# A change to a kernel

A Trainium2 kernel in raw Bass. Each change is traced through the code before it is run; then its result is given, and at the end why.

## The inputs

From the reference program:

~~~python
kernel_name = 'mk_adj_resnorm_d4_adj_r2_82d9f9'
~~~

The reference program's inputs, by name, type and shape:

~~~text
x: float32 [4096, 64]
adj: float32 [4096, 4096]
L0_gnn_weight: float32 [64, 64]
L0_gnn_bias: float32 [64]
L1_gnn_W1: float32 [64, 64]
L1_gnn_wih1: float32 [192, 64]
L1_gnn_whh1: float32 [192, 64]
L1_gnn_bih1: float32 [192]
L1_gnn_bhh1: float32 [192]
L1_gnn_W2: float32 [64, 64]
L1_gnn_wih2: float32 [192, 64]
L1_gnn_whh2: float32 [192, 64]
L1_gnn_bih2: float32 [192]
L1_gnn_bhh2: float32 [192]
L2_gnn_W: float32 [64, 64]
L3_gnn_W: float32 [64, 128]
~~~

## The kernel

This version passes the check below.

~~~python
from contextlib import ExitStack
import concourse.bass as bass
from concourse import mybir
N, D = 4096, 64
P = 128
JB = N // P
GC = 512
G = N // GC
B = GC // P
Q = G // 2
JP = JB // 2
NLOAD = 16
MAX_NEIGH = 100
STEP = 128
KEEP = 127 * STEP
CUT = KEEP - MAX_NEIGH * STEP
SCALE = 256.0
GATE = 4096.0
EPS = 1e-5
LAYERS = 5
EARLY = JB - 2 * B
ALU = mybir.AluOpType
ACT = mybir.ActivationFunctionType
AX = mybir.AxisListType.X
F32, F16, BF16 = mybir.dt.float32, mybir.dt.float16, mybir.dt.bfloat16
FP8, I16 = mybir.dt.float8e4, mybir.dt.int16
def build(nc, a):
    with ExitStack() as ctx:
        def sb(name, shape, dt=F32):
            return ctx.enter_context(nc.sbuf_tensor(name, shape, dt))
        def ps(name, shape):
            return ctx.enter_context(nc.psum_tensor(name, shape, F32))
        def sem(name):
            return ctx.enter_context(nc.semaphore(name))
        adjT = sb("adjT", [P, Q, JB, 2 * GC], FP8)
        x16 = sb("x16", [P, N], F16)
        m = sb("m", [P, 2, GC])
        m16 = sb("m16", [P, 2, GC], F16)
        xrow = sb("xrow", [P, JB, D])
        hrow = sb("hrow", [P, JB, D])
        S = [sb(f"S{i}", [P, JB, 2 * D], F16) for i in range(2)]
        wgt = sb("wgt", [P, 2, 2, GC], I16)
        yT = sb("yT", [P, 2, GC])
        rz0 = sb("rz", [P, B, 2 * D])
        rz = [rz0[:, :, :], wgt[:, 0, :, :].rearrange("p t c -> p (t c)").bitcast(F32).rearrange("p (b d) -> p b d", b=B)]
        nn = sb("nn", [P, B, D])
        t1 = sb("t1", [P, B, D])
        t2 = sb("t2", [P, B, D])
        ts = sb("ts", [P, B, D])
        z = sb("z", [P, B, D])
        zc = sb("zc", [P, B, D])
        sq = sb("sq", [P, B, D])
        stat = sb("stat", [P, 3, 2 * B])
        rstd = sb("rstd", [P, 2 * B])
        mhalf = sb("mhalf", [P, JB])
        ones = sb("ones", [P, GC], BF16)
        cutw = sb("cutw", [P, P], BF16)
        degsum = sb("degsum", [P, JB])
        deg1 = sb("deg1", [P, JB])
        rdeg = sb("rdeg", [P, JB])
        scaleb = sb("scaleb", [P, B])
        dinv = sb("dinv", [P, JB])
        dinvS = sb("dinvS", [P, JB])
        consts = sb("consts", [P, 3 * P])
        tri = sb("tri", [P, P], BF16)
        fix = sb("fix", [P, P], BF16)
        eye8 = sb("eye8", [P, P], FP8)
        w_y = sb("w_y", [P, 4 * D])
        raw = m[:, :, :].rearrange("p i c -> p (i c)")
        w_i, w_h = [raw[:, 6 * D * i:6 * D * (i + 1)].rearrange("p (l c) -> p l c", l=2) for i in range(2)]
        w_m = t1[:, :, :].rearrange("p b d -> p (b d)").rearrange("p (l c) -> p l c", l=2)
        wx16 = sb("wx16", [P, 2, 2, 3 * D], F16)
        wm16 = sb("wm16", [P, 2, 2, 3 * D], F16)
        gate1 = sb("gate1", [34, P], BF16)
        brow = rz0[0:2, :, :].rearrange("p b d -> p (b d)").rearrange("p (l c) -> p l c", l=2)
        b16 = sb("b16", [34, 2, 4 * D], F16)
        w_a16 = sb("w_a16", [P, 2, D], F16)
        bias0 = sb("bias0", [P, D])
        identity = consts[:, 2 * P:3 * P]
        Y = [ps(f"Y{c}", [P, GC]) for c in range(2)]
        both = ps("both", [P, 2, B, 4 * D])
        gates = [both[:, c, :, :] for c in range(2)]
        V = [both[:, 1, 2 * c:2 * c + 2, :].rearrange("p b d -> p (b d)") for c in range(2)]
        turn = [ps(f"turn{c}", [P, GC]) for c in range(2)]
        def rowsum(odd, half):
            return gates[odd][:, 2 * half, :].rearrange("p (b d) -> p b d", d=D)
        wide = [hrow[:, 2 * B * i:2 * B * (i + 1), :] for i in range(3)]
        picked = [rz0[:, :, :], hrow[:, 6 * B:8 * B, :].rearrange("p b d -> p (b d)").rearrange("p (b c) -> p b c", c=P)]
        load = [sem(f"load{i}") for i in range(NLOAD)]
        small_in = sem("small_in")
        gate_zero = sem("gate_zero")
        gate_in = sem("gate_in")
        gate_prod = sem("gate_prod")
        gate_const = sem("gate_const")
        x_in = [sem(f"x_in{g}") for g in range(G)]
        tri_in = sem("tri_in")
        consts_in = sem("consts_in")
        const_ready = sem("const_ready")
        bias_added = sem("bias_added")
        v_done = [sem(f"v_done{c}") for c in range(2)]
        w_ready = [sem(f"w_ready{c}") for c in range(2)]
        v_total = [sem(f"v_total{c}") for c in range(2)]
        deg_picked = [sem(f"deg_picked{c}") for c in range(2)]
        deg_in = sem("deg_in")
        deg_step = sem("deg_step")
        dinv_pow = sem("dinv_pow")
        dinv_ready = sem("dinv_ready")
        y_done = sem("y_done")
        y_half = sem("y_half")
        m_hi = sem("m_hi")
        m_ready = sem("m_ready")
        y0_out = [sem(f"y0_out{c}") for c in range(2)]
        y_out = sem("y_out")
        combined = sem("combined")
        sums_read = sem("sums_read")
        rz_ready = sem("rz_ready")
        n_in = sem("n_in")
        n_ready = sem("n_ready")
        chain = sem("chain")
        var_ready = sem("var_ready")
        rstd_ready = sem("rstd_ready")
        rows0_ready = sem("rows0_ready")
        rows_ready = sem("rows_ready")
        turned = sem("turned")
        xT_ready = sem("xT_ready")
        hi_ready = sem("hi_ready")
        t_ready = sem("t_ready")
        s_ready = sem("s_ready")
        stored = sem("stored")
        UNITS = [[(g * B, B) for g in range(G)] for _ in range(LAYERS)]
        UNITS[-1][-1:] = [(JB - B, B // 2), (JB - B // 2, B // 2)]
        def adj_tile(q, jb, c):
            return adjT[:, q, jb, c * GC:(c + 1) * GC]
        TURNS = {1: 0, 2: G, 4: 2 * G}
        SMALL = 16 * 9
        GATES = 16 * 20
        CONSTS = 11
        block = ctx.enter_context(nc.Block())
        @block.sync
        def _(sp):
            for g in range(G - 1, -1, -1):
                blk = slice(g * B, (g + 1) * B)
                sp.dma_start(xrow[:, blk, :], a["xrow"][:, blk, :]).then_inc(x_in[g], 16)
            sp.dma_start(bias0[:, :], a["bias"].to_broadcast([P, D])).then_inc(small_in, 16)
            for half in range(2):
                rows = slice(half * D, (half + 1) * D)
                sp.dma_start(w_y[rows, 0:D], a["L2W"]).then_inc(small_in, 16)
                sp.dma_start(w_y[rows, D:2 * D], a["L3WT"][D:2 * D, :]).then_inc(small_in, 16)
                sp.dma_start(w_y[rows, 2 * D:3 * D], a["L3WT"][0:D, :]).then_inc(small_in, 16)
                sp.dma_start(w_y[rows, 3 * D:4 * D], a["w0"]).then_inc(small_in, 16)
            for l in range(2):
                for half in range(2):
                    rows = slice(half * D, (half + 1) * D)
                    sp.dma_start(w_m[0:D, l, rows], a[f"W{l + 1}T"]).then_inc(gate_in, 16)
                    sp.dma_start(w_h[rows, l, 0:D], a[f"whh{l + 1}T"][:, 2 * D:3 * D]).then_inc(gate_in, 16)
                    sp.dma_start(w_h[rows, l, D:3 * D], a[f"whh{l + 1}T"][:, 0:2 * D]).then_inc(gate_in, 16)
                sp.dma_start(w_i[0:D, l, :], a[f"wih{l + 1}T"]).then_inc(gate_in, 16)
            sp.wait_ge(gate_zero, 2)
            for l in range(2):
                bih, bhh = a[f"bih{l + 1}"], a[f"bhh{l + 1}"]
                sp.dma_start(brow[0:1, l, D:4 * D], bih).then_inc(gate_in, 16)
                sp.dma_start(brow[1:2, l, 0:D], bhh[:, 2 * D:3 * D]).then_inc(gate_in, 16)
                sp.dma_start(brow[1:2, l, D:3 * D], bhh[:, 0:2 * D]).then_inc(gate_in, 16)
            for u, (b0, nb) in enumerate(UNITS[-1]):
                sp.wait_ge(rows_ready, 3 * G + u + 1)
                sp.dma_start(a["out"][:, b0:b0 + nb, :], xrow[:, b0:b0 + nb, :]).then_inc(stored, 16)
            sp.wait_ge(stored, 16 * len(UNITS[-1]))
        @block.gpsimd
        def _(pool):
            def root(n, blocks):
                pool.wait_ge(var_ready, n + 1)
                nc.gpsimd.tensor_tensor(rstd[:, 0:blocks], stat[:, 2, 0:blocks], mhalf[:, 0:blocks], ALU.pow)\
                    .then_inc(rstd_ready, 1)
            def split_rows(layer, g):
                blk = slice(g * B, (g + 1) * B)
                pool.wait_ge(rows_ready, (layer - 1) * G + g + 1)
                scale = dinvS[:, blk] if layer == 2 else scaleb[:, 0:B]
                pool.wait_ge(s_ready, (layer + 1) * G + g)
                rows = hrow if layer == 1 else xrow
                nc.gpsimd.tensor_tensor(ts[:, :, :], rows[:, blk, :], scale[:, :, None].to_broadcast([P, B, D]), ALU.mult)\
                    .then_inc(t_ready, 1)
                pool.wait_ge(t_ready, (layer - 1) * G + g + 1)
                pool.wait_ge(hi_ready, (layer - 1) * G + g + 1)
                s = S[(layer + 1) % 2][:, blk, :]
                nc.gpsimd.tensor_tensor(s[:, :, D:2 * D], ts[:, :, :], s[:, :, 0:D], ALU.subtract).then_inc(s_ready, 1)
            for q in range(Q):
                for n in range(JP):
                    i = q * JP + n
                    if i >= NLOAD:
                        pool.wait_ge(load[i % NLOAD], 16 * (i // NLOAD))
                    jp = JP - 1 - n
                    pool.dma_start(adjT[:, q, 2 * jp:2 * jp + 2, :], a["adjT"][q, jp]).then_inc(load[i % NLOAD], 16)
                    if i == 6:
                        pool.wait_ge(const_ready, CONSTS)
                        pool.wait_ge(small_in, SMALL)
                        pool.wait_ge(s_ready, G)
                        nc.gpsimd.tensor_tensor(xrow[:, :, :], xrow[:, :, :],
                                                bias0[:, None, :].to_broadcast([P, JB, D]), ALU.add).then_inc(bias_added, 1)
                    if q >= 2 and n == 13:
                        root(q - 2, 2 * B)
            root(Q - 2, 2 * B)
            root(Q - 1, 2 * B)
            pool.wait_ge(deg_step, 1)
            nc.gpsimd.tensor_tensor(dinv[:, :], deg1[:, :], mhalf[:, :], ALU.pow).then_inc(dinv_pow, 1)
            def m_lo(e):
                pool.wait_ge(s_ready, 3 * G + max(e - 2 * G - 1, 0))
                pool.wait_ge(m_hi, e - G + 1)
                nc.gpsimd.tensor_tensor(m16[0:D, e % 2, :], m[D:P, e % 2, :], m16[D:P, e % 2, :], ALU.subtract)\
                    .then_inc(m_ready, 1)
                pool.wait_ge(m_ready, e - G + 1)
            for g in range(G):
                split_rows(1, g)
            pool.wait_ge(dinv_ready, 2)
            for layer in (2, 3, 4):
                if layer == 2:
                    m_lo(2 * G)
                    m_lo(2 * G + 1)
                for g, (_, nb) in enumerate(UNITS[layer]):
                    if layer == 2 and 1 <= g < G - 2:
                        m_lo(2 * G + g + 1)
                    root(Q + (layer - 2) * G + g, nb)
                    if layer < 4:
                        split_rows(layer, g)
        @block.scalar
        def _(act):
            act.dma_start(consts[:, 0:P], a["consts"][:, 0:P]).then_inc(tri_in, 16)
            act.dma_start(consts[:, P:3 * P], a["consts"][:, P:3 * P]).then_inc(consts_in, 16)
            def take_y(layer, g):
                e = layer * G + g
                act.wait_ge(y_done, e + 1)
                if layer == 0:
                    if g >= 2:
                        act.wait_ge(combined, g - 1)
                    nc.scalar.activation(yT[:, 0, :], Y[0][:, :], ACT.Copy).then_inc(y0_out[0], 1)
                    return
                act.wait_ge(combined, e - 1)
                nb = UNITS[layer][g][1]
                if layer in (1, 2):
                    nc.scalar.activation(yT[D:P, e % 2, :], Y[e % 2][0:D, :], ACT.Copy, scale=1.0 / SCALE).then_inc(y_half, 1)
                    act.wait_ge(y_out, e - G + 1)
                    nc.scalar.activation(m16[D:P, e % 2, :], m[D:P, e % 2, :], ACT.Copy).then_inc(m_hi, 1)
                else:
                    nc.scalar.activation(yT[:, e % 2, 0:nb * P], Y[e % 2][:, 0:nb * P], ACT.Copy).then_inc(y_out, 1)
            def take_xT(layer, g):
                act.wait_ge(turned, TURNS[layer] + g + 1)
                nc.scalar.activation(x16[:, g * GC:(g + 1) * GC], turn[g % 2][:, :], ACT.Copy).then_inc(xT_ready, 1)
            def hi_of_rows(layer, g):
                blk = slice(g * B, (g + 1) * B)
                hi = S[(layer + 1) % 2][:, blk, 0:D]
                if layer == 2:
                    act.wait_ge(t_ready, G + g + 1)
                    nc.scalar.activation(hi, ts[:, :, :], ACT.Copy).then_inc(hi_ready, 1)
                else:
                    act.wait_ge(rows_ready, (layer - 1) * G + g + 1)
                    rows = hrow if layer == 1 else xrow
                    nc.scalar.activation(hi, rows[:, blk, :], ACT.Copy, scale=SCALE).then_inc(hi_ready, 1)
            for q in range(Q):
                for t in range(JB):
                    for c in range(2):
                        act.wait_ge(v_done[c], q * JB + t + 1)
                        nc.scalar.activation(wgt[:, c, t % 2, :], V[c][:, :], ACT.Relu).then_inc(w_ready[c], 1)
                take_y(0, 2 * q)
            def gate(layer, g):
                e = layer * G + g
                act.wait_ge(combined, e + 1)
                if e > G + 1:
                    act.wait_ge(rows_ready, e - G - 1)
                nc.scalar.activation(rz[g % 2], gates[g % 2][:, :, D:3 * D], ACT.Sigmoid, scale=1.0 / GATE)\
                    .then_inc(rz_ready, 1)
            def new(layer, g):
                act.wait_ge(n_in, (layer - 1) * G + g + 1)
                nc.scalar.activation(nn[:, :, :], t2[:, :, :], ACT.Tanh).then_inc(n_ready, 1)
            for layer in range(1, LAYERS):
                units = len(UNITS[layer])
                if layer in TURNS:
                    take_xT(layer, 0)
                    take_xT(layer, 1)
                take_y(layer, 0)
                take_y(layer, 1)
                for g in range(units):
                    if layer in (1, 2):
                        gate(layer, g)
                        if g >= 1:
                            hi_of_rows(layer, g - 1)
                        new(layer, g)
                    if 1 <= g < G - 1 and layer in TURNS:
                        take_xT(layer, g + 1)
                    if 1 <= g < units - 1:
                        take_y(layer, g + 1)
                    if layer == 3:
                        hi_of_rows(layer, g)
                if layer in (1, 2):
                    hi_of_rows(layer, G - 1)
        @block.vector
        def _(dve):
            steps = [0]
            def did(ins):
                steps[0] += 1
                ins.then_inc(chain, 1)
            def after():
                dve.wait_ge(chain, steps[0])
            def norm(n, z, zc, sq, dst, ready):
                blocks = z.shape[1]
                after()
                did(nc.vector.tensor_reduce(stat[:, 0, 0:blocks], z, AX, ALU.add))
                after()
                did(nc.vector.scalar_tensor_tensor(out=zc, in0=stat[:, 0, 0:blocks, None].to_broadcast([P, blocks, D]),
                                                   scalar=-1.0 / D, in1=z, op0=ALU.mult, op1=ALU.add))
                after()
                did(nc.vector.tensor_tensor(sq, zc, zc, ALU.mult))
                after()
                did(nc.vector.tensor_reduce(stat[:, 1, 0:blocks], sq, AX, ALU.add))
                after()
                nc.vector.tensor_scalar(stat[:, 2, 0:blocks], stat[:, 1, 0:blocks], 1.0 / D, EPS, ALU.mult, ALU.add)\
                    .then_inc(var_ready, 1)
                dve.wait_ge(rstd_ready, n + 1)
                nc.vector.tensor_tensor(dst, zc, rstd[:, 0:blocks, None].to_broadcast([P, blocks, D]), ALU.mult)\
                    .then_inc(ready, 1)
            def take_y(layer, g):
                e = layer * G + g
                if layer == 0:
                    dve.wait_ge(y_done, e + 1)
                    if g >= 2:
                        dve.wait_ge(combined, g - 1)
                    nc.vector.tensor_copy(yT[:, 1, :], Y[1][:, :]).then_inc(y0_out[1], 1)
                else:
                    dve.wait_ge(y_half, e - G + 1)
                    nc.vector.scalar_tensor_tensor(out=m[D:P, e % 2, :], in0=Y[e % 2][D:P, :], scalar=1.0 / SCALE,
                                                   in1=yT[D:P, e % 2, :], op0=ALU.mult, op1=ALU.add).then_inc(y_out, 1)
            def m_lo(e):
                dve.wait_ge(m_hi, e - G + 1)
                nc.vector.tensor_tensor(m16[0:D, e % 2, :], m[D:P, e % 2, :], m16[D:P, e % 2, :], ALU.subtract)\
                    .then_inc(m_ready, 1)
            def rows0(q):
                pair = xrow[:, 2 * q * B:(2 * q + 2) * B, :]
                if q == 0:
                    dve.wait_ge(bias_added, 1)
                dve.wait_ge(combined, 2 * q + 2)
                did(nc.vector.tensor_tensor(wide[0].rearrange("p (c b) d -> p c (b d)", c=2), gates[0][:, 0:4:2, :],
                                            pair.rearrange("p (c b) d -> p c (b d)", c=2), ALU.add))
                norm(q, wide[0], wide[1], wide[2], pair, rows0_ready)
            def pick_degree(q, c):
                dve.wait_ge(v_total[c], q + 1)
                if q >= 1:
                    dve.wait_ge(deg_in, 2 * q)
                nc.vector.tensor_tensor(picked[c], V[c][:, :].rearrange("p (b c) -> p b c", c=P),
                                        identity[:, None, :].to_broadcast([P, B, P]), ALU.mult)\
                    .then_inc(deg_picked[c], 1)
            def sum_degree(q):
                for c in range(2):
                    e = 2 * q + c
                    dve.wait_ge(deg_picked[c], q + 1)
                    nc.vector.tensor_reduce(degsum[:, e * B:(e + 1) * B], picked[c], AX, ALU.add).then_inc(deg_in, 1)
            def split_rows0(q):
                blk = slice(2 * q * B, (2 * q + 2) * B)
                dve.wait_ge(rows0_ready, q + 1)
                did(nc.vector.tensor_scalar(S[1][:, blk, 0:D], xrow[:, blk, :], SCALE, None, ALU.mult))
                after()
                nc.vector.scalar_tensor_tensor(out=S[1][:, blk, D:2 * D], in0=xrow[:, blk, :], scalar=SCALE,
                                               in1=S[1][:, blk, 0:D], op0=ALU.mult, op1=ALU.subtract).then_inc(s_ready, 2)
            nc.vector.memset(cutw[:, :], -float(CUT) / P).then_inc(const_ready, 1)
            nc.vector.memset(ones[:, :], 1.0).then_inc(const_ready, 1)
            nc.vector.memset(brow[:, :, :], 0.0).then_inc(gate_zero, 1)
            dve.wait_ge(tri_in, 16)
            nc.vector.tensor_copy(tri[:, :], consts[:, 0:P]).then_inc(const_ready, 1)
            dve.wait_ge(consts_in, 16)
            nc.vector.tensor_copy(fix[:, :], consts[:, P:2 * P]).then_inc(const_ready, 1)
            for g in range(G - 1, -1, -1):
                blk = slice(g * B, (g + 1) * B)
                dve.wait_ge(x_in[g], 16)
                did(nc.vector.tensor_scalar(S[0][:, blk, 0:D], xrow[:, blk, :], SCALE, None, ALU.mult))
                after()
                nc.vector.scalar_tensor_tensor(out=S[0][:, blk, D:2 * D], in0=xrow[:, blk, :], scalar=SCALE,
                                               in1=S[0][:, blk, 0:D], op0=ALU.mult, op1=ALU.subtract).then_inc(s_ready, 1)
                if g == G - 1:
                    nc.vector.memset(b16[:, :, :], 0.0).then_inc(gate_zero, 1)
                    nc.vector.memset(mhalf[:, :], -0.5).then_inc(const_ready, 1)
                    nc.vector.memset(scaleb[:, :], SCALE).then_inc(const_ready, 1)
                    nc.vector.memset(gate1[:, :], GATE).then_inc(const_ready, 1)
                    nc.vector.tensor_copy(eye8[:, :], consts[:, 2 * P:3 * P], saturate=False).then_inc(const_ready, 1)
            dve.wait_ge(small_in, SMALL)
            nc.vector.tensor_scalar(w_y[:, 0:2 * D], w_y[:, 0:2 * D], 1.0 / SCALE, None, ALU.mult).then_inc(const_ready, 1)
            did(nc.vector.tensor_scalar(w_a16[:, 0, :], w_y[:, 2 * D:3 * D], SCALE, None, ALU.mult))
            after()
            nc.vector.scalar_tensor_tensor(out=w_a16[:, 1, :], in0=w_y[:, 2 * D:3 * D], scalar=SCALE, in1=w_a16[:, 0, :],
                                           op0=ALU.mult, op1=ALU.subtract).then_inc(const_ready, 1)
            nc.vector.tensor_scalar(w_y[:, 3 * D:4 * D], w_y[:, 3 * D:4 * D], 2.0 ** (127 - MAX_NEIGH) / SCALE, None,
                                    ALU.mult).then_inc(const_ready, 1)
            dve.wait_ge(gate_in, GATES)
            did(nc.vector.tensor_scalar(wx16[:, :, 0, :], w_h, GATE / SCALE, None, ALU.mult))
            after()
            nc.vector.scalar_tensor_tensor(out=wx16[:, :, 1, :], in0=w_h, scalar=GATE / SCALE, in1=wx16[:, :, 0, :],
                                           op0=ALU.mult, op1=ALU.subtract).then_inc(gate_const, 1)
            nc.vector.tensor_copy(b16[0:2, :, :], brow[:, :, :]).then_inc(gate_const, 1)
            dve.wait_ge(gate_const, 2)
            nc.vector.tensor_tensor(b16[32:34, :, :], brow[:, :, :], b16[0:2, :, :], ALU.subtract).then_inc(gate_const, 1)
            dve.wait_ge(gate_const, 3)
            for q in range(Q):
                if q == Q - 1:
                    rows0(q - 1)
                    split_rows0(q - 1)
                pick_degree(q, 0)
                pick_degree(q, 1)
                take_y(0, 2 * q + 1)
                if q == 0:
                    dve.wait_ge(gate_prod, 2)
                    prod = gates[0][:, 0:4:2, 0:3 * D]
                    did(nc.vector.tensor_scalar(wm16[:, :, 0, :], prod, GATE, None, ALU.mult))
                    after()
                    nc.vector.scalar_tensor_tensor(out=wm16[:, :, 1, :], in0=prod, scalar=GATE, in1=wm16[:, :, 0, :],
                                                   op0=ALU.mult, op1=ALU.subtract).then_inc(gate_const, 1)
                if q < Q - 1:
                    sum_degree(q)
                if 1 <= q < Q - 1:
                    rows0(q - 1)
                    split_rows0(q - 1)
            rows0(Q - 1)
            split_rows0(Q - 1)
            def degrees():
                sum_degree(Q - 1)
                dve.wait_ge(deg_in, G)
                nc.vector.tensor_scalar(deg1[:, :], degsum[:, :], -1.0 / STEP, 1.0 - CUT / STEP, ALU.mult, ALU.add)\
                    .then_inc(deg_step, 1)
                dve.wait_ge(deg_step, 1)
                nc.vector.reciprocal(rdeg[:, :], deg1[:, :]).then_inc(dinv_ready, 1)
            def gated(layer, g, old):
                e = layer * G + g
                dve.wait_ge(rz_ready, e - G + 1)
                did(nc.vector.scalar_tensor_tensor(out=t1[:, :, :], in0=gates[g % 2][:, :, 0:D], scalar=1.0 / GATE,
                                                   in1=rz[g % 2][:, :, 0:D], op0=ALU.mult, op1=ALU.mult))
                after()
                nc.vector.scalar_tensor_tensor(out=t2[:, :, :], in0=gates[g % 2][:, :, 3 * D:4 * D], scalar=1.0 / GATE,
                                               in1=t1[:, :, :], op0=ALU.mult, op1=ALU.add).then_inc(n_in, 1)
                dve.wait_ge(n_ready, e - G + 1)
                did(nc.vector.tensor_tensor(t1[:, :, :], old, nn[:, :, :], ALU.subtract))
                after()
                did(nc.vector.tensor_tensor(t2[:, :, :], t1[:, :, :], rz[g % 2][:, :, D:2 * D], ALU.mult))
                after()
                did(nc.vector.tensor_tensor(z[:, :, :], t2[:, :, :], nn[:, :, :], ALU.add))
                after()
            degrees()
            for layer in range(1, LAYERS):
                if layer == 2:
                    dve.wait_ge(dinv_pow, 1)
                    nc.vector.tensor_scalar(dinvS[:, :], dinv[:, :], SCALE, None, ALU.mult).then_inc(dinv_ready, 1)
                    dve.wait_ge(dinv_ready, 2)
                for g, (b0, nb) in enumerate(UNITS[layer]):
                    e = layer * G + g
                    blk = slice(b0, b0 + nb)
                    if layer in (1, 2) and g == 0:
                        take_y(layer, 0)
                        if layer == 1:
                            m_lo(e)
                        take_y(layer, 1)
                        if layer == 1:
                            m_lo(e + 1)
                    if layer == 1:
                        gated(1, g, xrow[:, blk, :])
                        nc.vector.tensor_scalar(hrow[:, blk, :], z[:, :, :], 0.0, None, ALU.max).then_inc(rows_ready, 1)
                        if 1 <= g < G - 1:
                            take_y(1, g + 1)
                            m_lo(e + 1)
                        continue
                    if layer == 2:
                        gated(2, g, hrow[:, blk, :])
                        did(nc.vector.scalar_tensor_tensor(out=z[:, :, :], in0=z[:, :, :], scalar=0.0,
                                                           in1=xrow[:, blk, :], op0=ALU.max, op1=ALU.add))
                        if 1 <= g < G - 1:
                            take_y(2, g + 1)
                            if g == G - 2:
                                m_lo(e + 1)
                    if layer == 3:
                        dve.wait_ge(combined, e + 1)
                        nc.vector.tensor_tensor(t2[:, :, :], rowsum(g % 2, 0),
                                                dinv[:, blk, None].to_broadcast([P, B, D]), ALU.mult).then_inc(sums_read, 1)
                        dve.wait_ge(sums_read, g + 1)
                        did(nc.vector.tensor_tensor(z[:, :, :], t2[:, :, :], xrow[:, blk, :], ALU.add))
                    if layer == 4:
                        dve.wait_ge(combined, e + 1)
                        did(nc.vector.tensor_tensor(t2[:, 0:nb, :], rowsum(g % 2, 0)[:, 0:nb, :],
                                                    rdeg[:, blk, None].to_broadcast([P, nb, D]), ALU.mult))
                        after()
                        nc.vector.scalar_tensor_tensor(out=t1[:, 0:nb, :], in0=rowsum(g % 2, 1)[:, 0:nb, :],
                                                       scalar=SCALE ** -2, in1=t2[:, 0:nb, :], op0=ALU.mult,
                                                       op1=ALU.add).then_inc(sums_read, 1)
                        dve.wait_ge(sums_read, G + g + 1)
                        did(nc.vector.tensor_tensor(z[:, 0:nb, :], t1[:, 0:nb, :], xrow[:, blk, :], ALU.add))
                    norm(Q + (layer - 2) * G + g, z[:, 0:nb, :], zc[:, 0:nb, :], sq[:, 0:nb, :], xrow[:, blk, :], rows_ready)
        @block.tensor
        def _(pe):
            def transpose_features(layer, g):
                n = TURNS[layer] + g
                if n >= 2:
                    pe.wait_ge(xT_ready, n - 1)
                if g < 2:
                    pe.wait_ge(s_ready, layer * G + g + 1)
                for b in range(B):
                    mm = nc.tensor.matmul(turn[g % 2][:, b * P:(b + 1) * P], S[layer % 2][:, g * B + b, :], eye8[:, :],
                                          start=True, stop=True)
                mm.then_inc(turned, 1)
            def combine(layer, g):
                e = layer * G + g
                if layer == 0:
                    pe.wait_ge(y0_out[g % 2], g // 2 + 1)
                    if g >= 2:
                        pe.wait_ge(rows0_ready, g // 2)
                elif layer in (1, 2):
                    pe.wait_ge(m_ready, e - G + 1)
                else:
                    pe.wait_ge(y_out, e - G + 1)
                if layer in (1, 2, 4):
                    pe.wait_ge(xT_ready, TURNS[layer] + min(g + 1, G))
                if layer == 1 and g == 0:
                    pe.wait_ge(rows0_ready, Q)
                elif layer == 1 and g == 1:
                    pe.wait_ge(deg_picked[0], Q)
                    pe.wait_ge(deg_picked[1], Q)
                elif layer in (1, 2):
                    pe.wait_ge(n_in, e - G - 1)
                elif layer == 3 and g < 2:
                    pe.wait_ge(n_in, 2 * G - 1 + g)
                elif layer >= 3:
                    pe.wait_ge(sums_read, e - 3 * G - 1)
                b0, nb = UNITS[layer][g]
                for b in range(nb):
                    c0 = (b0 + b) * P
                    y = yT[:, g % 2, b * P:(b + 1) * P]
                    if layer == 0:
                        mm = nc.tensor.matmul(rowsum(0, g % 2)[:, b, :], y, w_y[:, 3 * D:4 * D], start=True, stop=True)
                    if layer in (1, 2):
                        l, to = layer - 1, gates[g % 2][:, b, :]
                        nc.tensor.matmul(to, gate1[:, :], b16[:, l, :], start=True, stop=True)
                        for part in range(2):
                            nc.tensor.matmul(to[:, 0:3 * D], x16[:, c0:c0 + P], wx16[:, l, part, :], start=False,
                                             stop=True, skip_group_check=True)
                        for part in range(2):
                            mm = nc.tensor.matmul(to[:, D:4 * D], m16[:, g % 2, b * P:(b + 1) * P], wm16[:, l, part, :],
                                                  start=False, stop=True, skip_group_check=True)
                    if layer == 3:
                        mm = nc.tensor.matmul(rowsum(g % 2, 0)[:, b, :], y, w_y[:, 0:D], start=True, stop=True)
                    if layer == 4:
                        nc.tensor.matmul(rowsum(g % 2, 0)[:, b, :], y, w_y[:, D:2 * D], start=True, stop=True)
                        own = rowsum(g % 2, 1)[:, b, :]
                        for part in range(2):
                            mm = nc.tensor.matmul(own, x16[:, c0:c0 + P], w_a16[:, part, :], start=(part == 0), stop=(part == 1))
                mm.then_inc(combined, 1)
            def weigh(q, t, c):
                if t == 0 and q >= 1:
                    pe.wait_ge(y0_out[c], q)
                jb = JB - 1 - t
                if q == 0 and t % B == 0:
                    pe.wait_ge(s_ready, t // B + 1)
                mm = nc.tensor.matmul(Y[c][:, :], S[0][:, jb, :], wgt[:, c, t % 2, :].bitcast(BF16),
                                      start=(t == 0), stop=(t == JB - 1), skip_group_check=True)
                if t == JB - 1:
                    mm.then_inc(y_done, 1)
            pe.wait_ge(const_ready, 2)
            for _ in range(6):
                nc.tensor.matmul(V[0][:, :], cutw[:, :], ones[:, :], start=True, stop=True)
            pe.wait_ge(const_ready, 3)
            for q in range(Q):
                for t in range(JB):
                    jb = JB - 1 - t
                    if t % 2 == 0:
                        i = q * JP + t // 2
                        pe.wait_ge(load[i % NLOAD], 16 * (i // NLOAD + 1))
                    for c in range(2):
                        if t == 0:
                            if q >= 1:
                                pe.wait_ge(deg_picked[c], q)
                            nc.tensor.matmul(V[c][:, :], cutw[:, :], ones[:, :], start=True, stop=False,
                                             skip_group_check=True)
                        else:
                            if q == 0 and t == 1:
                                pe.wait_ge(const_ready, 4)
                            pe.wait_ge(w_ready[c], q * JB + t)
                            nc.tensor.matmul(V[c][:, :], fix[:, :], adj_tile(q, jb + 1, c), start=False, stop=False,
                                             skip_group_check=True)
                        nc.tensor.matmul(V[c][:, :], tri[:, :], adj_tile(q, jb, c), start=False, stop=False,
                                         skip_group_check=True).then_inc(v_done[c], 1)
                        if t >= 1:
                            weigh(q, t - 1, c)
                    if q == Q - 1 and t == 6:
                        combine(0, 2 * q - 2)
                        combine(0, 2 * q - 1)
                if q == 0:
                    pe.wait_ge(gate_in, GATES)
                if q == 1:
                    pe.wait_ge(const_ready, CONSTS)
                    pe.wait_ge(gate_const, 4)
                for c in range(2):
                    if q == 0:
                        mm = nc.tensor.matmul(gates[0][:, 2 * c, 0:3 * D], w_m[0:D, c, :], w_i[0:D, c, :], start=True, stop=True)
                        mm.then_inc(gate_prod, 1)
                    elif q < Q - 1:
                        combine(0, 2 * q - 2 + c)
                    pe.wait_ge(w_ready[c], (q + 1) * JB)
                    nc.tensor.matmul(V[c][:, :], fix[:, :], adj_tile(q, 0, c), start=False, stop=True,
                                     skip_group_check=True).then_inc(v_total[c], 1)
                    weigh(q, JB - 1, c)
            def product(layer, g, first, last):
                if first == last:
                    return
                if first == 0:
                    if layer == 1 and g < 2:
                        pe.wait_ge(y0_out[g], Q)
                    else:
                        pe.wait_ge(y_out, (layer - 1) * G + g - 1)
                b0, nb = UNITS[layer][g]
                q, c0 = b0 // (2 * B), b0 % (2 * B) * P
                cols = adjT[:, q, :, c0:c0 + nb * P]
                for jb in range(first, last):
                    if g < 2 and jb % B == 0:
                        pe.wait_ge(s_ready, layer * G + jb // B + 1)
                    mm = nc.tensor.matmul(Y[g % 2][:, 0:nb * P], S[layer % 2][:, jb, :], cols[:, jb, :],
                                          start=(jb == 0), stop=(jb == JB - 1), skip_group_check=True)
                if last == JB:
                    if layer == 3:
                        for b in range(B):
                            mm = nc.tensor.matmul(Y[g % 2][:, b * P:(b + 1) * P], S[1][:, g * B + b, :], eye8[:, :],
                                                  start=False, stop=True, skip_group_check=True)
                    mm.then_inc(y_done, 1)
            def first_two(layer, a, b):
                at = 0
                for g, lo, hi in ((0, 0, EARLY), (1, 0, EARLY), (0, EARLY, JB - B), (1, EARLY, EARLY + 2),
                                  (0, JB - B, JB), (1, EARLY + 2, JB)):
                    x, y = max(a, at), min(b, at + hi - lo)
                    if x < y:
                        product(layer, g, lo + x - at, lo + y - at)
                    at += hi - lo
            for layer in range(1, LAYERS):
                c, t = {1: (7, 48), 2: (16, 50), 3: (13, 50), 4: (5, 50)}[layer]
                first_two(layer, 0, c)
                if layer == 1:
                    combine(0, G - 2)
                combine(layer - 1, G - 1)
                first_two(layer, c, t)
                if layer in TURNS:
                    transpose_features(layer, 0)
                    transpose_features(layer, 1)
                first_two(layer, t, 64)
                for g in range(2, len(UNITS[layer])):
                    first = g == 2
                    if first:
                        early = {1: 12, 2: 12, 3: 4, 4: 4}[layer]
                        product(layer, g, 0, early)
                        combine(layer, 0)
                    c, t = {1: (15, 15), 2: (20, 20), 3: (6, 14), 4: (6, 14)}[layer]
                    if layer == 2 and g < 5:
                        c = {2: 20, 3: 28, 4: 24}[g]
                    elif first:
                        c = 18 if layer == 1 else 12
                    elif g >= G - 1 and layer == 4:
                        c = 10
                    t = max(c, t)
                    product(layer, g, early if first else 0, c)
                    combine(layer, g - 1)
                    product(layer, g, c, t)
                    if layer in TURNS and g < G:
                        transpose_features(layer, g)
                    product(layer, g, t, JB)
            combine(LAYERS - 1, len(UNITS[-1]) - 1)
def kernel(x, adj, L0_gnn_weight, L0_gnn_bias, L1_gnn_W1, L1_gnn_wih1, L1_gnn_whh1, L1_gnn_bih1, L1_gnn_bhh1,
           L1_gnn_W2, L1_gnn_wih2, L1_gnn_whh2, L1_gnn_bih2, L1_gnn_bhh2, L2_gnn_W, L3_gnn_W):
    import numpy as np
    import concourse.bacc as bacc
    from concourse.bass_utils import run_bass_kernel_spmd
    def flat(v):
        return np.ascontiguousarray(v)
    x, adj = np.asarray(x), np.asarray(adj)
    behind = np.tril(np.ones((P, P), np.float32), -1)
    eye = np.eye(P, dtype=np.float32)
    tri = KEEP * eye - STEP * behind
    arrays = {
        "adjT": flat(adj.reshape(Q, 2 * GC, JP, 2, P).transpose(0, 2, 4, 3, 1)).reshape(Q, JP, P, 4 * GC),
        "xrow": flat(x.reshape(JB, P, D).transpose(1, 0, 2)),
        "consts": flat(np.concatenate([tri, -STEP - tri, eye], axis=1)),
        "w0": flat(L0_gnn_weight), "bias": flat(np.asarray(L0_gnn_bias).reshape(1, D)),
        "W1T": flat(np.asarray(L1_gnn_W1).T), "W2T": flat(np.asarray(L1_gnn_W2).T),
        "wih1T": flat(np.asarray(L1_gnn_wih1).T), "wih2T": flat(np.asarray(L1_gnn_wih2).T),
        "whh1T": flat(np.asarray(L1_gnn_whh1).T), "whh2T": flat(np.asarray(L1_gnn_whh2).T),
        "bih1": flat(np.asarray(L1_gnn_bih1).reshape(1, 3 * D)), "bhh1": flat(np.asarray(L1_gnn_bhh1).reshape(1, 3 * D)),
        "bih2": flat(np.asarray(L1_gnn_bih2).reshape(1, 3 * D)), "bhh2": flat(np.asarray(L1_gnn_bhh2).reshape(1, 3 * D)),
        "L2W": flat(L2_gnn_W), "L3WT": flat(np.asarray(L3_gnn_W).T),
    }
    nc = bacc.Bacc("TRN2", target_bir_lowering=False, num_devices=1)
    aps = {n: nc.dram_tensor(f"in_{n}", v.shape, mybir.dt.from_np(v.dtype), kind="ExternalInput").ap()
           for n, v in arrays.items()}
    aps["out"] = nc.dram_tensor("out_rows", (P, JB, D), F32, kind="ExternalOutput").ap()
    build(nc, aps)
    r = run_bass_kernel_spmd(nc, [{f"in_{n}": v for n, v in arrays.items()}], core_ids=[0])
    rows = r.results[0]["out_rows"]
    return flat(rows.reshape(P, JB, D).transpose(1, 0, 2)).reshape(N, D)
~~~

## The check

Each version is built for the chip and then run in the instruction-level simulator with its race detector on. The run must end, and the outputs must be finite and agree with the reference within bounds. A version can fail by a data race, a semaphore race, a deadlock, NaN or inf, wrong values, a read of memory that it has not written, or a refusal by the build. The simulator fills memory that was never written with NaN and refuses most reads of bytes that still belong to an earlier tile. The race detector takes semaphore waits and drains, with what follows from them, as order. Queue order serves between TensorE's matmuls and transposes, except in the row-tile case below; on another engine it does not order a compute instruction's write after an earlier compute instruction's read, whatever the distance. It also counts as data races, when nothing orders them, two engines on one PSUM bank and 32-partition quadrant, reads included; two matmuls from different row tiles of one tiling mode into one bank and quadrant; and two Pool instructions in which different Q7 cores both read or both write the same 16 partitions, the cores being counted from each operand's start partition. A wait on an engine's compute instruction covers its earlier compute instructions. Most reads of SBUF or PSUM bytes last written under another tensor's name are refused, padding included.

## Change 1, to the kernel above

~~~diff
--- before.py
+++ after.py
@@ -202,22 +202,11 @@
             root(Q - 1, 2 * B)
             pool.wait_ge(deg_step, 1)
             nc.gpsimd.tensor_tensor(dinv[:, :], deg1[:, :], mhalf[:, :], ALU.pow).then_inc(dinv_pow, 1)
-            def m_lo(e):
-                pool.wait_ge(s_ready, 3 * G + max(e - 2 * G - 1, 0))
-                pool.wait_ge(m_hi, e - G + 1)
-                nc.gpsimd.tensor_tensor(m16[0:D, e % 2, :], m[D:P, e % 2, :], m16[D:P, e % 2, :], ALU.subtract)\
-                    .then_inc(m_ready, 1)
-                pool.wait_ge(m_ready, e - G + 1)
             for g in range(G):
                 split_rows(1, g)
             pool.wait_ge(dinv_ready, 2)
             for layer in (2, 3, 4):
-                if layer == 2:
-                    m_lo(2 * G)
-                    m_lo(2 * G + 1)
                 for g, (_, nb) in enumerate(UNITS[layer]):
-                    if layer == 2 and 1 <= g < G - 2:
-                        m_lo(2 * G + g + 1)
                     root(Q + (layer - 2) * G + g, nb)
                     if layer < 4:
                         split_rows(layer, g)
@@ -299,21 +288,33 @@
                 ins.then_inc(chain, 1)
             def after():
                 dve.wait_ge(chain, steps[0])
-            def norm(n, z, zc, sq, dst, ready):
+            last = [0, 0]
+            def both_halves(step, signal=None):
+                for h in range(2):
+                    dve.wait_ge(chain, last[h])
+                    ins = step(h)
+                    if h == 1 and signal is not None:
+                        ins.then_inc(signal, 1)
+                    else:
+                        did(ins)
+                        last[h] = steps[0]
+            def halves(blocks):
+                return [slice(h * blocks // 2, (h + 1) * blocks // 2) for h in range(2)]
+            def norm(n, z, zc, sq, dst, ready, m_of=None):
+                H = halves(z.shape[1])
+                size = [P, z.shape[1] // 2, D]
+                both_halves(lambda h: nc.vector.tensor_reduce(stat[:, 0, H[h]], z[:, H[h], :], AX, ALU.add))
+                both_halves(lambda h: nc.vector.scalar_tensor_tensor(
+                    out=zc[:, H[h], :], in0=stat[:, 0, H[h], None].to_broadcast(size), scalar=-1.0 / D,
+                    in1=z[:, H[h], :], op0=ALU.mult, op1=ALU.add))
+                if m_of is not None:
+                    m_lo(m_of)
+                both_halves(lambda h: nc.vector.tensor_tensor(sq[:, H[h], :], zc[:, H[h], :], zc[:, H[h], :], ALU.mult))
+                both_halves(lambda h: nc.vector.tensor_reduce(stat[:, 1, H[h]], sq[:, H[h], :], AX, ALU.add))
+                both_halves(lambda h: nc.vector.tensor_scalar(stat[:, 2, H[h]], stat[:, 1, H[h]], 1.0 / D, EPS,
+                                                              ALU.mult, ALU.add), var_ready)
+                dve.wait_ge(rstd_ready, n + 1)
                 blocks = z.shape[1]
-                after()
-                did(nc.vector.tensor_reduce(stat[:, 0, 0:blocks], z, AX, ALU.add))
-                after()
-                did(nc.vector.scalar_tensor_tensor(out=zc, in0=stat[:, 0, 0:blocks, None].to_broadcast([P, blocks, D]),
-                                                   scalar=-1.0 / D, in1=z, op0=ALU.mult, op1=ALU.add))
-                after()
-                did(nc.vector.tensor_tensor(sq, zc, zc, ALU.mult))
-                after()
-                did(nc.vector.tensor_reduce(stat[:, 1, 0:blocks], sq, AX, ALU.add))
-                after()
-                nc.vector.tensor_scalar(stat[:, 2, 0:blocks], stat[:, 1, 0:blocks], 1.0 / D, EPS, ALU.mult, ALU.add)\
-                    .then_inc(var_ready, 1)
-                dve.wait_ge(rstd_ready, n + 1)
                 nc.vector.tensor_tensor(dst, zc, rstd[:, 0:blocks, None].to_broadcast([P, blocks, D]), ALU.mult)\
                     .then_inc(ready, 1)
             def take_y(layer, g):
@@ -336,8 +337,8 @@
                 if q == 0:
                     dve.wait_ge(bias_added, 1)
                 dve.wait_ge(combined, 2 * q + 2)
-                did(nc.vector.tensor_tensor(wide[0].rearrange("p (c b) d -> p c (b d)", c=2), gates[0][:, 0:4:2, :],
-                                            pair.rearrange("p (c b) d -> p c (b d)", c=2), ALU.add))
+                both_halves(lambda h: nc.vector.tensor_tensor(wide[0][:, h * B:(h + 1) * B, :], rowsum(0, h),
+                                                              pair[:, h * B:(h + 1) * B, :], ALU.add))
                 norm(q, wide[0], wide[1], wide[2], pair, rows0_ready)
             def pick_degree(q, c):
                 dve.wait_ge(v_total[c], q + 1)
@@ -423,21 +424,23 @@
                     .then_inc(deg_step, 1)
                 dve.wait_ge(deg_step, 1)
                 nc.vector.reciprocal(rdeg[:, :], deg1[:, :]).then_inc(dinv_ready, 1)
-            def gated(layer, g, old):
+            def gated(layer, g, old, m_of=None):
                 e = layer * G + g
                 dve.wait_ge(rz_ready, e - G + 1)
-                did(nc.vector.scalar_tensor_tensor(out=t1[:, :, :], in0=gates[g % 2][:, :, 0:D], scalar=1.0 / GATE,
-                                                   in1=rz[g % 2][:, :, 0:D], op0=ALU.mult, op1=ALU.mult))
-                after()
-                nc.vector.scalar_tensor_tensor(out=t2[:, :, :], in0=gates[g % 2][:, :, 3 * D:4 * D], scalar=1.0 / GATE,
-                                               in1=t1[:, :, :], op0=ALU.mult, op1=ALU.add).then_inc(n_in, 1)
+                H = halves(B)
+                gate_sums, rz_of = gates[g % 2], rz[g % 2]
+                both_halves(lambda h: nc.vector.scalar_tensor_tensor(
+                    out=t1[:, H[h], :], in0=gate_sums[:, H[h], 0:D], scalar=1.0 / GATE, in1=rz_of[:, H[h], 0:D],
+                    op0=ALU.mult, op1=ALU.mult))
+                both_halves(lambda h: nc.vector.scalar_tensor_tensor(
+                    out=t2[:, H[h], :], in0=gate_sums[:, H[h], 3 * D:4 * D], scalar=1.0 / GATE, in1=t1[:, H[h], :],
+                    op0=ALU.mult, op1=ALU.add), n_in)
+                if m_of is not None:
+                    m_lo(m_of)
                 dve.wait_ge(n_ready, e - G + 1)
-                did(nc.vector.tensor_tensor(t1[:, :, :], old, nn[:, :, :], ALU.subtract))
-                after()
-                did(nc.vector.tensor_tensor(t2[:, :, :], t1[:, :, :], rz[g % 2][:, :, D:2 * D], ALU.mult))
-                after()
-                did(nc.vector.tensor_tensor(z[:, :, :], t2[:, :, :], nn[:, :, :], ALU.add))
-                after()
+                both_halves(lambda h: nc.vector.tensor_tensor(t1[:, H[h], :], old[:, H[h], :], nn[:, H[h], :], ALU.subtract))
+                both_halves(lambda h: nc.vector.tensor_tensor(t2[:, H[h], :], t1[:, H[h], :], rz_of[:, H[h], D:2 * D], ALU.mult))
+                both_halves(lambda h: nc.vector.tensor_tensor(z[:, H[h], :], t2[:, H[h], :], nn[:, H[h], :], ALU.add))
             degrees()
             for layer in range(1, LAYERS):
                 if layer == 2:
@@ -446,46 +449,53 @@
                     dve.wait_ge(dinv_ready, 2)
                 for g, (b0, nb) in enumerate(UNITS[layer]):
                     e = layer * G + g
-                    blk = slice(b0, b0 + nb)
+                    blk, H = slice(b0, b0 + nb), halves(nb)
                     if layer in (1, 2) and g == 0:
                         take_y(layer, 0)
-                        if layer == 1:
+                        if layer < 3:
                             m_lo(e)
                         take_y(layer, 1)
-                        if layer == 1:
+                        if layer < 3:
                             m_lo(e + 1)
                     if layer == 1:
                         gated(1, g, xrow[:, blk, :])
-                        nc.vector.tensor_scalar(hrow[:, blk, :], z[:, :, :], 0.0, None, ALU.max).then_inc(rows_ready, 1)
+                        both_halves(lambda h: nc.vector.tensor_scalar(hrow[:, b0 + 2 * h:b0 + 2 * h + 2, :], z[:, H[h], :], 0.0,
+                                                                      None, ALU.max), rows_ready)
                         if 1 <= g < G - 1:
                             take_y(1, g + 1)
                             m_lo(e + 1)
                         continue
                     if layer == 2:
-                        gated(2, g, hrow[:, blk, :])
-                        did(nc.vector.scalar_tensor_tensor(out=z[:, :, :], in0=z[:, :, :], scalar=0.0,
-                                                           in1=xrow[:, blk, :], op0=ALU.max, op1=ALU.add))
-                        if 1 <= g < G - 1:
+                        soon = 1 <= g < G - 2
+                        if soon:
                             take_y(2, g + 1)
-                            if g == G - 2:
-                                m_lo(e + 1)
+                        gated(2, g, hrow[:, blk, :], e + 1 if soon else None)
+                        both_halves(lambda h: nc.vector.scalar_tensor_tensor(
+                            out=z[:, H[h], :], in0=z[:, H[h], :], scalar=0.0, in1=xrow[:, blk, :][:, H[h], :],
+                            op0=ALU.max, op1=ALU.add))
+                        if g == G - 2:
+                            take_y(2, g + 1)
                     if layer == 3:
                         dve.wait_ge(combined, e + 1)
-                        nc.vector.tensor_tensor(t2[:, :, :], rowsum(g % 2, 0),
-                                                dinv[:, blk, None].to_broadcast([P, B, D]), ALU.mult).then_inc(sums_read, 1)
+                        both_halves(lambda h: nc.vector.tensor_tensor(
+                            t2[:, H[h], :], rowsum(g % 2, 0)[:, H[h], :],
+                            dinv[:, blk][:, H[h], None].to_broadcast([P, nb // 2, D]), ALU.mult), sums_read)
                         dve.wait_ge(sums_read, g + 1)
-                        did(nc.vector.tensor_tensor(z[:, :, :], t2[:, :, :], xrow[:, blk, :], ALU.add))
+                        both_halves(lambda h: nc.vector.tensor_tensor(z[:, H[h], :], t2[:, H[h], :], xrow[:, blk, :][:, H[h], :],
+                                                                      ALU.add))
                     if layer == 4:
                         dve.wait_ge(combined, e + 1)
-                        did(nc.vector.tensor_tensor(t2[:, 0:nb, :], rowsum(g % 2, 0)[:, 0:nb, :],
-                                                    rdeg[:, blk, None].to_broadcast([P, nb, D]), ALU.mult))
-                        after()
-                        nc.vector.scalar_tensor_tensor(out=t1[:, 0:nb, :], in0=rowsum(g % 2, 1)[:, 0:nb, :],
-                                                       scalar=SCALE ** -2, in1=t2[:, 0:nb, :], op0=ALU.mult,
-                                                       op1=ALU.add).then_inc(sums_read, 1)
+                        both_halves(lambda h: nc.vector.tensor_tensor(
+                            t2[:, H[h], :], rowsum(g % 2, 0)[:, H[h], :],
+                            rdeg[:, blk][:, H[h], None].to_broadcast([P, nb // 2, D]), ALU.mult))
+                        both_halves(lambda h: nc.vector.scalar_tensor_tensor(
+                            out=t1[:, H[h], :], in0=rowsum(g % 2, 1)[:, H[h], :], scalar=SCALE ** -2, in1=t2[:, H[h], :],
+                            op0=ALU.mult, op1=ALU.add), sums_read)
                         dve.wait_ge(sums_read, G + g + 1)
-                        did(nc.vector.tensor_tensor(z[:, 0:nb, :], t1[:, 0:nb, :], xrow[:, blk, :], ALU.add))
-                    norm(Q + (layer - 2) * G + g, z[:, 0:nb, :], zc[:, 0:nb, :], sq[:, 0:nb, :], xrow[:, blk, :], rows_ready)
+                        both_halves(lambda h: nc.vector.tensor_tensor(z[:, H[h], :], t1[:, H[h], :], xrow[:, blk, :][:, H[h], :],
+                                                                      ALU.add))
+                    norm(Q + (layer - 2) * G + g, z[:, 0:nb, :], zc[:, 0:nb, :], sq[:, 0:nb, :], xrow[:, blk, :], rows_ready,
+                         e + 1 if layer == 2 and g == G - 2 else None)
         @block.tensor
         def _(pe):
             def transpose_features(layer, g):
@@ -629,7 +639,7 @@
                         product(layer, g, lo + x - at, lo + y - at)
                     at += hi - lo
             for layer in range(1, LAYERS):
-                c, t = {1: (7, 48), 2: (16, 50), 3: (13, 50), 4: (5, 50)}[layer]
+                c, t = {1: (7, 48), 2: (14, 50), 3: (16, 50), 4: (5, 50)}[layer]
                 first_two(layer, 0, c)
                 if layer == 1:
                     combine(0, G - 2)
@@ -642,12 +652,12 @@
                 for g in range(2, len(UNITS[layer])):
                     first = g == 2
                     if first:
-                        early = {1: 12, 2: 12, 3: 4, 4: 4}[layer]
+                        early = {1: 10, 2: 10, 3: 4, 4: 4}[layer]
                         product(layer, g, 0, early)
                         combine(layer, 0)
-                    c, t = {1: (15, 15), 2: (20, 20), 3: (6, 14), 4: (6, 14)}[layer]
+                    c, t = {1: (15, 15), 2: (16, 16), 3: (6, 14), 4: (6, 14)}[layer]
                     if layer == 2 and g < 5:
-                        c = {2: 20, 3: 28, 4: 24}[g]
+                        c = {2: 16, 3: 20, 4: 16}[g]
                     elif first:
                         c = 18 if layer == 1 else 12
                     elif g >= G - 1 and layer == 4:
~~~

### Trace

1. Hunks in order.
 - Pool: the local `m_lo` and its layer 2 calls go. With them go the waits on `s_ready`, `m_hi` and `m_ready`.
 - Vector: `last`, `both_halves` and `halves` are new. `norm` runs in two halves over `z`, `zc`, `sq` and `stat`, on `chain`, `var_ready` and `rstd_ready`, with an optional `m_lo(m_of)`.
 - `rows0`: two adds from `rowsum(0, h)` into `wide[0]`.
 - `gated`: halves of `t1`, `t2`, `z`; `n_in` on the second half; optional `m_lo` before the `n_ready` wait.
 - Layer loop: layer 1 `hrow` in halves; layer 2 puts `take_y(2, g + 1)` before `gated` for g = 1..5 and after it for g = 6; layers 3 and 4 in halves on `sums_read`.
 - TensorE: placement numbers change, `(14, 50)`, `(16, 50)`, early 10/10, c = 16/20/16.
 - ScalarE has no hunk.

2. Slices. `halves(8)` gives 0:4 and 4:8, `halves(4)` gives 0:2 and 2:4, and `halves(2)` gives 0:1 and 1:2. `rowsum(0, h)` is row 2h of `gates[0]` viewed as [P, 4, 64], the same elements as the old `gates[0][:, 0:4:2, :]`. It is one PSUM input per instruction with fp32 SBUF output. The shapes agree and the operands are legal.

3. Does `both_halves` order read after write within a half? In `norm`, the reduce of half h waits for `chain` at `last[h]`, set by the `did` that wrote `z[:, H[h], :]`. `rows0` and layers 2, 3 and 4 all end with a plain `did` for both halves. `zc`, `sq`, `stat` 1 and `stat` 2 each wait on the same half's previous step. With `var_ready`, half 0 is earlier on the same engine, so Pool's `pool.wait_ge(var_ready, n + 1)` covers both halves. `dve.wait_ge(rstd_ready, n + 1)` then closes the return.

4. Write after read across units. The last multiply of `norm` reads `zc` and signals only `ready`. The next overwrite of `zc` waits on chain steps issued after that multiply, and waiting on an engine's later compute instruction covers its earlier compute instructions. In `rows0`, `wide[0]` was last read before `rstd_ready`. The first call waits for `chain >= 0`, but `wide[0]` has no earlier user: `picked[1]` is in `hrow[:, 6 * B:8 * B, :]`.

5. Layer 1 units. The second `hrow` half signals `rows_ready`, leaving `last[1]` at the second `z` add. The next `t1[:, H[1], :]` write waits for that add, which follows all `t1` reads. The next `z` write waits for a later `t2` step, covering the unsignalled-on-chain `hrow` half. ScalarE reads `t2` after `n_in`, which is on the second half and so covers the first, and DVE rewrites it after `n_ready`. No unordered pair arises.

6. `m_ready` count. Layer 1 gives 8. Layer 2 gives units 0 and 1 before the loop, units 2..6 from `gated` at g = 1..5, and unit 7 from `norm` at g = 6, for 16 in all and in ascending order. Overwriting `m16[0:D, e % 2, :]` needs `combine` of e-2 finished. `m_lo` waits for `m_hi`, and ScalarE raised `m_hi` after `act.wait_ge(combined, e - 1)`. The removed Pool waits guarded nothing else: `split_rows` keeps its own `s_ready`, `t_ready` and `hi_ready` waits.

7. Does the early `take_y` fit the ScalarE order? DVE `take_y` for a layer 2 unit begins `dve.wait_ge(y_half, e - G + 1)`. `y_half` comes only from ScalarE's `take_y`. The ScalarE loop for one g runs:
 - `gate(layer, g)`
 - `hi_of_rows(layer, g - 1)` when g >= 1
 - `new(layer, g)`
 - `take_xT(layer, g + 1)`
 - `take_y(layer, g + 1)`

 `new` begins `act.wait_ge(n_in, (layer - 1) * G + g + 1)`.

8. Layer 1, middle trip g = 3 (e = 11). DVE runs `gated(1, 3, ...)`, whose `n_in` reaches 4; ScalarE's `new(1, 3)` wants 4 and passes, then issues `take_y(1, 4)`. DVE calls `take_y(1, 4)` only after `gated`. The orders match, so layer 1 runs through.

9. Layer 2, g = 0. Before the loop ScalarE issues `take_y(2, 0)` and `take_y(2, 1)`, making `y_half` 9 and 10. DVE's preamble wants 9 and 10, and its two `m_lo` calls want `m_hi` 9 and 10; ScalarE supplies each after the matching `y_out`. For unit 1, `act.wait_ge(combined, 16)` needs `combine(1, 7)`, fed by layer 1's `m_ready` and `n_in`, already given. `soon` is false, `gated(2, 0, ...)` raises `n_in` to 9, and `new(2, 0)` passes at 9. `norm` and Pool's root complete.

10. Layer 2, g = 1 (e = 17). `soon = 1 <= g < G - 2` is true, so DVE first executes `take_y(2, 2)` with e = 18, waiting for `y_half >= 11`. The count is 10. The eleventh increment is in ScalarE's `take_y(2, 2)`, after `new(2, 1)` in the same in-order stream. `new(2, 1)` waits for `n_in >= 8 + 1 + 1 = 10`. `n_in` is 9, and the tenth increment is in DVE's `gated(2, 1, ...)`, placed after the blocked `take_y`.

11. Can another source supply either count? `n_in` is raised only in `gated`, `y_half` only in ScalarE's `take_y`. The Trainium skill, on the ScalarE and VectorE queues, calls them strict FIFO, so neither later instruction can pass the blocked wait. The cycle is closed: DVE needs `y_half` 11, ScalarE needs `n_in` 10. No timing avoids it.

12. The remaining places. At g = 6, `take_y(2, 7)` stands after `gated`, which would suit ScalarE. Layers 3 and 4 wait on `sums_read` before reading the unsignalled second halves. For TensorE, `first_two(2, 0, 14)` needs `s_ready` up to 20, from the first four `split_rows(1, g)`; those need only `rows_ready` 4, available before `combine(1, 7)`. Layer 1's early 10 keeps the `y_out` wait. Neither breaks the cycle nor fails ahead of it.

13. Weighing: the half-wise chains appear ordered in everything executed before layer 2, g = 1. At that point the moved `take_y(2, g + 1)` waits on ScalarE work that itself waits on the `n_in` behind it. This is certain on every schedule and no earlier fault was found. The forecast is a deadlock in layer 2 at g = 1.

Verdict before the run: it deadlocks (chance of passing: 2 in 100).

### Result

The version deadlocked.

~~~text
DeadlockException: Deadlock detected!
simulate(): machine quiescent with 9 timeline(s) still parked — deadlock:
  Core 0: DVE waits for ACT, ACT waits for DVE.
  Core 0: DVE is stuck at I-1806 (TensorScalarPtr, kernel.py:329): y_half (Sem146) is 10 and must be >= 11. ACT I-1099 (Activation, kernel.py:228) would add 1, but comes 3 instructions after I-1094, where ACT is stuck; 5 more instructions would add to it.
  Core 0: ACT is stuck at I-1094 (Activation, kernel.py:261): n_in (Sem155) is 9 and must be >= 10. DVE I-1815 (TensorScalarPtr, kernel.py:435) would add 1, but comes 5 instructions after I-1806, where DVE is stuck; 6 more instructions would add to it.
  Core 0: PL is stuck at I-295 (TensorTensor, kernel.py:172): var_ready (Sem158) is 5 and must be >= 6. DVE I-1854 (TensorScalarPtr, kernel.py:314) would add 1, but comes 25 instructions after I-1806, where DVE is stuck; 23 more instructions would add to it.
  Core 0: PE is stuck at I-4638 (EventSemaphore, just before kernel.py:542): m_ready (Sem148) is 10 and must be >= 11. DVE I-1817 (TensorTensor, kernel.py:333) would add 1, but comes 6 instructions after I-1806, where DVE is stuck; 5 more instructions would add to it.
  Core 0: SP is stuck at I-91 (DMACopy, kernel.py:166): rows_ready (Sem161) is 9 and must be >= 25. DVE I-1856 (TensorTensor, kernel.py:318) would add 1, but come
~~~

## Trying a fix

Steps 7, 10 and 11 found this fault: DVE waits for `y_half` 11 in the early `take_y(2, 2)`, ACT for `n_in` 10 in `new(2, 1)`. The repair here raises `n_in` before DVE waits for `y_half`; Pool and PE only wait behind DVE.

~~~diff
--- before.py
+++ after.py
@@ -437,4 +437,5 @@
                     op0=ALU.mult, op1=ALU.add), n_in)
                 if m_of is not None:
+                    take_y(layer, g + 1)
                     m_lo(m_of)
                 dve.wait_ge(n_ready, e - G + 1)
@@ -468,6 +469,4 @@
                     if layer == 2:
                         soon = 1 <= g < G - 2
-                        if soon:
-                            take_y(2, g + 1)
                         gated(2, g, hrow[:, blk, :], e + 1 if soon else None)
                         both_halves(lambda h: nc.vector.scalar_tensor_tensor(
~~~

For g = 1 to 5, DVE raises `n_in` before waiting for `y_half`, so ScalarE can finish `new` and reach `take_y`. Its wait for `combined` also orders the reuse of `m` and `m16`. The counts stay eight per layer, with no new memory. TensorE's combine of unit g uses an `m_ready` already given. The remaining risk is an ordering fault in the later half-wise layers that the deadlock hid; the recount finds none, so passing is likely. Chance of passing: 90 in 100.

The patched version passed the check.

The pass confirms that raising `n_in` before DVE waits for `y_half` cures the cycle, and that the half-wise code behind the old stop holds; the patched version was not run on a chip. The patch gives up the early `take_y(2, g + 1)` ahead of `gated` for g = 1 to 5, but keeps the halves and `m_lo` on DVE. ScalarE's order of `new` and `take_y` is another place to mend, so raising `n_in` first is not the only repair. That swap would have to be confined to layer 2, g = 1 to 5. In layer 1 and at layer 2, g = 6, DVE waits for `n_ready` before its `take_y`, so a ScalarE `take_y` ahead of `new` would wait for `y_out` and close a new cycle.

## Why change 1 failed

An in-order engine must not wait for an increment that its partner issues only after seeing a signal placed behind that wait. Before the change, DVE called `take_y(2, g + 1)` after `gated`, which matched ScalarE's order of `new` and then `take_y`.

The rule comes from the code's waits and from the Trainium skill's PSUM page, which calls the ScalarE and VectorE queues strict FIFO. A chip would hang too (not run).

The trace in hindsight. The forecast of a deadlock was right. Steps 10 and 11 decided it, and both hold. The first run settles the cycle and that layer 1 and layer 2, g = 0 ran through, as steps 8 and 9 said. It stopped before it could test the g = 6 trip or the half-wise chains of layers 3 and 4; the patched version keeps that structure and passed the check. The TensorE part of step 12 had run by then, since PE was parked at `combine(2, 2)`, waiting for `m_ready` 11. In that part the word "only" is too strong: `split_rows(1, 3)` also waits for `hi_ready` 4, which ScalarE gives in `hi_of_rows(1, 3)` after `gate(1, 4)`. That needs `combine(1, 4)`, which comes before `combine(1, 7)`, so the conclusion stands. No step rested on left-out lines.

To carry over. When a wait is moved ahead of a signalling instruction on one engine, run the partner engine's stream for the same trip: the increment awaited must not stand behind a wait for the signal that was just postponed.
